# A change to a kernel

A Trainium2 kernel in raw Bass for eight cores. Each change is traced through the code before it is run; then its result is given, and at the end why.

## The inputs

From the reference program:

~~~python
kernel_name = 'mk_hybrid_d1_jaxref_1024_317c5b'
~~~

The reference program's inputs, by name, type and shape, before any split over the cores:

~~~text
L0_attn_a_x: float32 [8, 2048, 1024]
L0_attn_a_q_proj_weight: float32 [1024, 1024]
L0_attn_a_k_proj_weight: float32 [1024, 1024]
L0_attn_a_v_proj_weight: float32 [1024, 1024]
L0_attn_a_o_proj_weight: float32 [1024, 1024]
L0_attn_b_Wq: float32 [1024, 1024]
L0_attn_b_Wv: float32 [1024, 1024]
L0_attn_b_Wg: float32 [1024, 1024]
L0_attn_b_Wo: float32 [1024, 1024]
L0_attn_b_beta: float32 [16]
L0_attn_b_ln_gamma: float32 [1024]
L0_attn_b_ln_beta: float32 [1024]
L0_ffn_gw1: float32 [256, 1024]
L0_ffn_gb1: float32 [256]
L0_ffn_gw2: float32 [8, 256]
L0_ffn_gb2: float32 [8]
L0_ffn_qWm: float32 [1024, 1024]
L0_ffn_qU: float32 [8, 1024, 16]
L0_ffn_qS: float32 [8, 16]
L0_ffn_qV: float32 [8, 16, 1024]
L0_ffn_qb: float32 [1024]
L0_ffn_kWm: float32 [1024, 1024]
L0_ffn_kU: float32 [8, 1024, 16]
L0_ffn_kS: float32 [8, 16]
L0_ffn_kV: float32 [8, 16, 1024]
L0_ffn_kb: float32 [1024]
L0_ffn_vWm: float32 [1024, 1024]
L0_ffn_vU: float32 [8, 1024, 16]
L0_ffn_vS: float32 [8, 16]
L0_ffn_vV: float32 [8, 16, 1024]
L0_ffn_vb: float32 [1024]
L0_ffn_oWm: float32 [1024, 1024]
L0_ffn_oU: float32 [8, 1024, 16]
L0_ffn_oS: float32 [8, 16]
L0_ffn_oV: float32 [8, 16, 1024]
L0_ffn_ob: float32 [1024]
~~~

## The kernel

This version passes the check below. Parts that the changes do not touch are left out, as marked.

~~~python
import numpy as np
import ml_dtypes
import concourse.bass as bass
import concourse.mybir as mybir
from concourse.bass_utils import run_bass_kernel_spmd
F32 = mybir.dt.float32
BF16 = mybir.dt.bfloat16
AF = mybir.ActivationFunctionType
ALU = mybir.AluOpType
AX = mybir.AxisListType
D = 1024
T = 2048
ND = 8
NT = 16
NP = 8
DH = 64
CH = 512
EPS = 1e-5
ASCALE = float(DH) ** -0.5
NRING = 6
FFN = ("f1", "f2")
class Grp:
    def __init__(self, kind, L, args, n, w, by="v", source=None):
        self.kind, self.L, self.args = kind, L, args
        self.n, self.w, self.by, self.source = n, w, by, source
        self.done_k = None
        self.f = self.rel = self.bank = None
        self.before = None
class Cyc:
    def __init__(self, g, tk, last):
        self.g, self.tk, self.last = g, tk, last
        self.tiles = []
        self.pv = self.dn = None
class Att:
    def __init__(self, L, h, p, n):
        self.L, self.h, self.p = L, h, p
        self.n = n
        self.gi = None
class Plan:
    def __init__(self):
        self.steps = []
        self.at = {}
# ... lines 43 to 51 left out
        self.norms = []
    def step(self, *a):
        self.steps.append(a)
    def count(self, name, key=None, n=1):
        self.cnt[name] = self.cnt.get(name, 0) + n
        if key is not None:
            self.at[key] = self.cnt[name]
        return self.cnt[name]
    def delay(self, d, key, *a):
        self.later.append((self.tick + d, key, a))
    def flush(self, upto=None, key=None):
        keep = []
        for due, k, a in self.later:
            if (upto is not None and due <= upto) or (key is not None and k == key):
                self.special(a)
            else:
                keep.append((due, k, a))
        self.later = keep
    def special(self, a):
# ... lines 71 to 75 left out
        if a[0] == "ln2":
            L, t = a[1:]
            if L in ("a", "b"):
                self.count("pr", ("pr", L, t))
                self.step("pr", L, t)
            if t + 3 < NT:
                self.xl(L, t + 3)
    def advance(self):
        self.tick += 1
        self.flush(upto=self.tick)
    def begin(self, grp):
        bank = self.banks[self.turn % len(self.banks)]
        self.turn += 1
        grp.bank = bank
        grp.before = self.bank_user.get(bank)
        self.bank_user[bank] = grp
        self.nf += 1
        grp.f = self.nf
        self.at[("f", grp.kind, grp.L) + grp.args] = grp.f
    def atoms(self, grp, i0, i1):
        if i0 == 0:
            if grp.kind == "T":
                self.flush(key=("ln", grp.L, grp.args[0]))
            self.begin(grp)
        self.step("F", grp, i0, i1)
        if i1 == grp.n:
            if grp.by == "v":
                self.nv += 1
                grp.rel = self.nv
                self.at[("v", grp.kind, grp.L) + grp.args] = grp.rel
            else:
                self.na += 1
                grp.rel = self.na
                self.at[("a", grp.kind, grp.L) + grp.args] = grp.rel
            self.step("fe", grp)
            self.after(grp)
    def after(self, grp):
        L, k, a = grp.L, grp.kind, grp.args
        if k == "K":
            self.count("sq", ("sqk", L) + a)
# ... lines 116 to 122 left out
        elif k == "O" and a[1] == 1:
            t = a[0]
            self.step("xs", L, t)
            if L != "f2":
                self.norm(L, t)
            elif t + 3 < NT:
                self.xl(L, t + 3)
        elif k == "EV" and a[1] == 1:
# ... lines 131 to 134 left out
        elif k in ("EK", "EQ") and a[-1] == 1:
            self.raw_next(L, grp.rel)
    def raw_next(self, L, rel):
        if self.raws[L]:
            self.step("rl", L, self.raws[L].pop(0), "evicted", rel)
    def xl(self, L, t):
        if L in FFN:
            self.count("ob", ("ob", L, t))
        self.step("xl", L, t)
    def norm(self, L, t):
        self.count("ln1", ("ln1", L, t))
        self.step("ln1", L, t)
        self.delay(1, ("ln", L, t), "rs", L, t)
        self.delay(2, ("ln", L, t), "ln2", L, t)
    def dense(self, items):
        for it in items:
            if isinstance(it, Grp):
                self.atoms(it, 0, it.n)
                self.advance()
            else:
                self.do(it)
    def do(self, st):
        self.step(*st)
    def snap(self):
        return (self.nf, self.nv, self.na)
def build_plan():
    P = Plan()
    def o_items(L, tiles, by="v"):
        out = []
        for i, t in enumerate(tiles):
            if t == 0:
                out += [("xl", L, x) for x in range(3)]
            out.append(Grp("O", L, (t, 0), ND, 1.0))
            if L != "f2" and i > 1:
                out.append(Grp("T", L, (tiles[i - 2],), ND, 0.35, by))
            out.append(Grp("O", L, (t, 1), ND, 1.0))
        if L != "f2":
            out += [Grp("T", L, (x,), ND, 0.35, by) for x in tiles[-2:]]
        return out
    def f_pre(L):
        done = ("f", "Q", "a", 1, NP - 1, 1) if L == "f1" else ("f", "bg", "b", 3, 7)
        for key in ("Uv", "Uk", "Uq", ("V", 6), ("V", 7)):
            P.step("rl", L, key, "projected", done)
        P.step("vb", L, done)
    def kq_items(L, h, p, k_ch):
        out = []
        ek, eq = [], []
        if L in FFN:
            if k_ch and p + 1 < NP:
                ek = [Grp("EK", L, (p + 1, i), 4, 0.35) for i in range(2)]
# ... lines 185 to 193 left out
        nq = Grp("NQ", L, (h, p), 2, 1.0, source=qs[1])
        for g in nk + [nq]:
            P.at[("nid", g.kind, L) + g.args] = len(P.norms)
            P.norms.append(g)
        if len(ks) == 4:
            out += ks[:3] + [nk[0], ks[3]] + ek[:1] + [qs[0]] + ek[1:] + [nk[1], qs[1], nq] + eq
        elif len(ks) == 2:
            out += ks + [qs[0], nk[0], qs[1], nq]
        else:
            out += qs + [nq] + eq
        return out
    def do(st):
        if st[0] == "xl":
            P.xl(st[1], st[2])
        elif st[0] == "wl":
            P.count("wl" + st[2], st)
            P.step("wl", st)
        elif st[0] == "f_pre":
            f_pre(st[1])
        else:
            P.step(*st)
    P.do = do
    def needs(g):
        k, L, a = g.kind, g.L, g.args
        if k in ("K", "Q") and L in FFN:
            return [("E" + k, L) + ((a[0], 1) if k == "K" else (a[0], a[1], 1))]
        if k == "K" and a[1] >= 2 or k == "Q" and a[0] == 1:
            return [("T", "x", NT - 1)]
        if k == "EK":
            return [("K", L, a[0] - 1, 3)]
        if k == "EQ":
            return [("Q", L, 0, NP - 1, 1) if a[:2] == (1, 0) else ("Q", L, a[0], a[1] - 1, 1)]
        if k == "V":
            return [("T", "x", a[0])]
        if k == "T" and L != "x":
            return [("O", L, a[0] + 2, 0) if a[0] < 6 else ("O", L, 7, 1)]
        return []
    def attention(L, h, jobs):
        P.banks, P.turn = [7], 0
        P.step("att_on", P.nv, P.na)
        if h == 1:
            P.at[("base", L)] = P.nf
        causal = L == "a"
        cyc = []
        for p in range(NP):
            n = 8 * h + 8 if causal else NT
            g = Att(L, h, p, n)
            P.ng += 1
            g.gi = P.ng
            P.at[("att", L, h, p)] = g.gi
            for tk in range(n):
                c = Cyc(g, tk, tk == n - 1)
                for cl in range(2):
                    j = tk - 8 * h - 4 * cl
                    s = 128 * j if causal and j > 0 else 0
                    if s < CH:
                        P.nt += 1
                        c.tiles.append((cl, s, causal and j >= 0, P.nt))
                P.ncy += 1
                c.pv = P.ncy
                P.at[("cyc", P.nt)] = c
                for (_, _, _, ti) in c.tiles:
                    P.at[("tile", ti)] = c
                cyc.append(c)
        per = len(cyc) // NP
        queue, pre = [], []
        for items, by in jobs:
            for it in items:
                if isinstance(it, Grp):
                    late = 6 if it.kind in ("EK", "EQ") else 0
                    queue.append((it, min(by * per - 2 + late, len(cyc) - 1), (by - 1) * per, pre))
                    pre = []
                else:
                    pre.append(it)
        rest = pre
        wleft = [sum(it.w * it.n for it, b, _, _ in queue if b <= k) for k in range(len(cyc))]
        done_w = 0.0
        credit = 0.0
        cur, ai = None, 0
        def ready(e, k):
            it, early = e[0], e[2]
            if it.kind == "Q" and k < early:
                return False
            if it.source is not None:
                return it.source.done_k is not None and k >= it.source.done_k + 2
            return all(("f",) + key in P.at for key in needs(it))
        def run(e, k, a1):
            nonlocal cur, ai, done_w, credit
            it = e[0]
            if cur is None:
                for st in e[3]:
                    P.do(st)
                cur, ai = e, 0
            P.atoms(it, ai, a1)
            credit -= (a1 - ai) * it.w
            done_w += (a1 - ai) * it.w
            ai = a1
            if ai == it.n:
                it.done_k = k
                queue.remove(e)
                cur, ai = None, 0
        def first(k, small):
            for e in queue:
                if (e[0].n * e[0].w <= 3.0) == small:
                    if not ready(e, k):
                        return None
                    return e
            return None
        def fill(k, wide):
            e = cur
            if e is None and credit > (3.0 if wide else 6.0):
                e = first(k, False)
            if e is None and credit > 0:
                e = first(k, True)
            if e is not None:
                run(e, k, e[0].n)
        def overdue(k):
            while cur is not None or any(e[1] <= k for e in queue):
                e = cur or next(e for e in queue if e[1] <= k)
                run(e, k, e[0].n)
        pend = []
        def close(c):
            P.nd += 1
            for x in pend:
                x.dn = P.nd
            P.step("D", list(pend))
            pend.clear()
            if not c.last:
                return
            if h == 1 and L == "a" and c.g.p < 6:
                P.step("rl", "f1", ("V", c.g.p), "scored", c.pv)
            if h == 1 and L == "f1":
                P.step("bw", c.g.p, c.pv)
            P.flush(key="gn")
            P.step("ge", c.g, c)
            P.count("cx", ("cx", L, h, c.g.p))
            for i in range(10):
                P.delay(1 + i * min(c.g.n - 2, 10) // 10, "gn", "gn", c.g, i)
        def values(k):
            P.step("PV", cyc[k])
            pend.append(cyc[k])
        for k, c in enumerate(cyc):
            P.step("S", c)
            P.step("E", c)
            if any(m for _, _, m, _ in c.tiles):
                for (_, _, m, ti) in c.tiles:
                    if m:
                        P.count("mk", ("mk", ti))
                P.step("mk", c)
            rate = 0.0
            for k2 in range(k, len(cyc)):
                need = wleft[k2] - done_w
                if need > 0:
                    rate = max(rate, need / (k2 - k + 1))
            credit = min(credit, 10.0) + rate
            if k % 2:
                fill(k, True)
            elif k > 0:
                wide = rate > 4.5
                values(k - 2)
                if wide:
                    fill(k, True)
                values(k - 1)
                if not wide:
                    fill(k, False)
                close(cyc[k - 1])
                if wide:
                    fill(k, True)
            if any(e[1] <= k for e in queue):
                overdue(k)
            P.advance()
        values(len(cyc) - 2)
        values(len(cyc) - 1)
        close(cyc[-1])
        P.flush(key="gn")
        overdue(len(cyc))
        for st in rest:
            P.do(st)
    def second_half(L, k_ch):
        out = o_items(L, list(range(8)))
        at_ = [i for i, g in enumerate(out) if isinstance(g, Grp) and g.kind == "O" and g.args[1] == 0]
        jobs = [(kq_items(L, 1, 1, k_ch), 1)]
        if L == "a":
            out.insert(at_[NP - 2], ("f_pre", "f1"))
        for p in range(2, NP):
            jobs.append((out[at_[p - 2] if p > 2 else 0:at_[p - 1]] + kq_items(L, 1, p, k_ch), p))
        jobs.append((out[at_[NP - 2]:], NP))
        attention(L, 1, jobs)
    P.banks, P.turn = [7, 0, 1, 2, 3], 0
    do(("wl", "a", "K", 0, 0))
    do(("wl", "a", "Q", 0, 0))
    for t in range(3):
        P.xl("x", t)
    def do_x(st):
        if st[0] == "norm":
            P.norm("x", st[1])
        else:
            do(st)
    P.do = do_x
    kq = {(g.kind,) + g.args: g for g in kq_items("a", 0, 0, (0, 1)) if isinstance(g, Grp)}
    items = [("norm", 0), ("norm", 1)]
    for t in range(8):
# ... lines 396 to 404 left out
    P.flush(upto=P.tick + 5)
    late = {}
    for t in range(8, NT):
        x = [Grp("T", "x", (8,), ND, 0.35)] if t == 8 else []
        if t < NT - 2:
            x += [("norm", t + 2)]
        if t + 1 < NT:
            x.append(Grp("T", "x", (t + 1,), ND, 0.35))
        late[t] = x + [Grp("V", "a", (t, 0), ND, 1.0), Grp("V", "a", (t, 1), ND, 1.0)]
    jobs = []
    for p in range(2, NP):
        with_p = [8, 9] if p == 2 else [p + 7]
        x = kq_items("a", 0, p, (0, 1))
        for t in with_p:
            x = x[:4] + late[t] + x[4:] if t == with_p[-1] else late[t] + x
        jobs.append((x, p))
    jobs.append((late[NT - 1] + kq_items("a", 1, 0, (2, 3)), NP))
    attention("a", 0, jobs)
    P.flush(upto=P.tick + 5)
    do(("wl", "a", "O", 0, 0))
    second_half("a", (2, 3))
    P.flush(upto=P.tick + 5)
    def o_dense(L, tiles):
        its = o_items(L, tiles, "a")
        for g in its[:4]:
            P.atoms(g, 0, ND - 1)
        for g in its[:4]:
            P.atoms(g, ND - 1, ND)
            P.advance()
        P.dense(its[4:])
        P.flush(upto=P.tick + 5)
    def tail(L):
        P.banks, P.turn = [7, 0, 1, 2, 3], 0
        P.step("att_off", P.nt, P.nv)
        o_dense(L, list(range(8, NT)))
    def ffn(L):
        seq = [x for p in range(NP) for x in (("K", 0, p), ("Q", 0, p))] + [("Q", 1, 0), ("Q", 1, 1)]
        for p in range(1, NP):
            if p + 1 < NP:
                seq.append(("Q", 1, p + 1))
        P.raws[L] = seq
        if L == "f2":
            f_pre(L)
        P.step("f_load", L, P.ncy, P.nd)
# ... lines 449 to 465 left out
        items += [Grp("EQ", L, (0, 0, i), 4, 0.35) for i in range(2)]
        for m in range(NT):
            items += [Grp("V", L, (m, j), ND, 1.0) for j in range(2)]
        eo = [[Grp("EO", L, (blk, j), 1, 1.0) for j in range(2)] for blk in range(ND)]
        for it in kq_items(L, 0, 0, (0, 1, 2, 3)):
            items.append(it)
            if it.kind in ("K", "Q") and eo:
                items += eo.pop(0)
        for x in eo:
            items += x
        P.dense(items)
        P.flush(upto=P.tick + 5)
        jobs = []
        for p in range(1, NP):
            jobs.append((kq_items(L, 0, p, (0, 1, 2, 3)), p))
        jobs.append((kq_items(L, 1, 0, ()), NP))
        attention(L, 0, jobs)
        P.flush(upto=P.tick + 5)
        second_half(L, ())
        P.flush(upto=P.tick + 5)
    def b_layer():
# ... lines 487 to 489 left out
        P.banks, P.turn = [7, 0, 1, 2, 3, 4, 5, 6], 0
        def bap(c, d):
            P.count("ba", ("ba", c, d))
            P.step("bap", c, d)
        for c in range(4):
            o = {}
            if c >= 1:
                its = o_items("b", list(range(4 * c - 4, 4 * c)))
                n_o = [i for i, g in enumerate(its) if isinstance(g, Grp) and g.kind == "O" and g.args[1] == 0]
                o = {3: its[:n_o[1]], 4: its[n_o[1]:n_o[2]], 6: its[n_o[2]:n_o[3]], 7: its[n_o[3]:]}
            for d in range(ND):
# ... lines 501 to 506 left out
            if c == 3:
                for blk in range(6):
                    P.step("rl", "f2", ("V", blk), "projected", ("f", "bq", "b", 3, 7))
            P.dense([Grp("bs", "b", (c, 0), ND, 1.0), Grp("bs", "b", (c, 1), ND, 1.0)])
            P.step("bst", c)
# ... lines 512 to 521 left out
    def b_tail():
        o_dense("b", list(range(12, NT)))
# ... lines 524 to 528 left out
def _mk_consts():
    identb = np.eye(128, dtype=np.float32).astype(ml_dtypes.bfloat16)
    ones = np.ones((128, 128), dtype=ml_dtypes.bfloat16)
    p = np.arange(128)[:, None]
    f = np.arange(128)[None, :]
    tri = (f >= p).astype(np.float32)
    tri2 = np.concatenate([tri, tri], axis=1).astype(ml_dtypes.bfloat16)
    selp = np.zeros((128, 8), dtype=np.float32)
    for q in range(128):
        selp[q, q // 16] = 1.0
    return dict(IDENTB=identb, ONES=ones, TRI=tri2, SELP=selp)
ARENA = {"x": ("XB", None), "a": ("XA", "XB"), "f1": ("XB", "XA"),
         "b": ("XA", "XB"), "f2": ("XB", "XA")}
NEXT = {"x": "a", "a": "f1", "f1": "b", "b": "f2"}
SRC = {"x": "xin", "a": "xin", "f1": "Xs", "b": "Xs", "f2": "Xs"}
DST = {"a": "Xs", "f1": "Xs", "b": "Xs", "f2": "y"}
class Eng:
    def __init__(self, eng):
        self.e = eng
        self.seen = {}
    def wait_ge(self, sem, v):
        if v and v > self.seen.get(sem.name, 0):
            self.seen[sem.name] = v
            self.e.wait_ge(sem, v)
def build_program():
    nc = bass.Bass("TRN2", target_bir_lowering=False)
    P = build_plan()
    at = P.at
    dr = {}
    def din(name, shape, dtype=F32):
        dr[name] = nc.dram_tensor(name, shape, dtype, kind="ExternalInput")
# ... lines 560 to 583 left out
    dr["y"] = nc.dram_tensor("y", [T, D], F32, kind="ExternalOutput")
    dr["Xs"] = nc.dram_tensor("Xs", [T, D], F32, kind="Internal")
    def sb(name, shape, dt):
        return nc.alloc_sbuf_tensor(name, shape, dt)
    XA = sb("XA", [128, 16384], BF16)
    XB = sb("XB", [128, 16384], BF16)
    KT = sb("KT", [128, 16384], BF16)
    VT = sb("VT", [128, 16384], BF16)
    W1 = sb("W1", [128, 8192], BF16)
    ARE = {"XA": XA, "XB": XB}
    IDENTB = sb("IDENTBs", [128, 128], BF16)
    ONES = sb("ONESs", [128, 128], BF16)
    TRI = sb("TRIs", [128, 256], BF16)
    SELP = sb("SELPs", [128, 8], F32)
    CST = sb("CST", [128, 64], F32)
    FBQ, FBK = CST[:, 0:8], CST[:, 8:16]
    GB1, GB2 = CST[:, 16:18], CST[:, 18:26]
    FS = CST[:, 26:30]
    BETA, GAM, BET = CST[:, 30:38], CST[:, 38:46], CST[:, 46:54]
    EPSC = CST[:, 54:55]
    GW2 = sb("GW2s", [128, 16], F32)
    LAM = sb("LAM", [128, 8], F32)
    CAR = sb("CAR", [128, 8], F32)
    SM = sb("SM", [128, 96], F32)
    PWR = sb("PWR", [128, 2], F32)
    NEGC = sb("NEGC", [128, 16], F32)
    KMX = sb("KMX", [128, 32], F32)
    ONESF = sb("ONESF", [128, 1], F32)
    STT = [sb(f"STT{i}", [128, 12], F32) for i in range(2)]
    MV = [sb(f"MV{i}", [128, 2], F32) for i in range(2)]
    RSD = [sb(f"RSD{i}", [128, 2], F32) for i in range(2)]
    MISC = sb("MISC", [128, 29 * 1024], BF16)
    mo = [0]
    def misc(n):
        a = MISC[:, mo[0]:mo[0] + n]
        mo[0] += n
        return a
    RING = [misc(1024) for _ in range(NRING)]
    QT = [misc(1024) for _ in range(2)]
    KS = misc(1024)
    QS = misc(1024)
    RAWB = [misc(2048) for _ in range(2)]
    RAW = [a.bitcast(F32) for a in RAWB]
    LVT = {x: misc(1024) for x in "kqv"}
    LU = {x: misc(1024) for x in "kqv"}
    LVT["o"], LU["o"] = LVT["v"], LU["v"]
    SQ = misc(2048)
    DN = misc(1024).bitcast(F32)
    PVF = [misc(1024).bitcast(F32) for _ in range(2)]
    RB = [misc(1024).bitcast(F32) for _ in range(2)]
    OB = misc(2048).bitcast(F32)
# ... lines 635 to 637 left out
    ACC = {"a": MISC[:, 17408:19456].bitcast(F32), "b": MISC[:, 20480:22528].bitcast(F32)}
    YB = [[MISC[:, i * 4096 + d * 512:i * 4096 + (d + 1) * 512] for d in range(ND)]
          for i in range(2)]
    YQ = [MISC[:, 8192 + d * 512:8192 + (d + 1) * 512] for d in range(ND)]
    ST = [MISC[:, 12288 + i * 1024:12288 + (i + 1) * 1024].bitcast(F32) for i in range(2)]
    BM = [MISC[:, 14336 + i * 1024:14336 + (i + 1) * 1024].bitcast(F32) for i in range(4)]
    Z1 = [MISC[:, 18432 + i * 1024:18432 + (i + 1) * 1024].bitcast(F32) for i in range(2)] + PVF
    GT = [[VT[:, 8192 + i * 4096 + d * 512:8192 + i * 4096 + (d + 1) * 512]
           for d in range(ND)] for i in range(2)]
    BW = {"bv": KT[:, 0:8192], "bq": KT[:, 8192:16384], "bg": VT[:, 0:8192]}
    PSD = [nc.alloc_psum_tensor(f"psd{i}", [128, 1024], F32) for i in range(2)]
    PSX = [nc.alloc_psum_tensor(f"psx{i}", [128, 512], F32) for i in range(4)]
    BK = [PSD[0][:, 0:512], PSD[0][:, 512:1024], PSD[1][:, 0:512], PSD[1][:, 512:1024],
          PSX[0][:], PSX[1][:], PSX[2][:], PSX[3][:]]
    PVB = [BK[4], BK[5]]
    DENB = BK[6]
    def xcol(name, dt, t0, n):
        o = (t0 // 1024) * 8192 + dt * 1024 + t0 % 1024
        return ARE[name][:, o:o + n]
    def xt(L, dt, t0, n):
        return xcol(ARENA[L][0], dt, t0, n)
    def ctx(L, dt, t0, n):
        return xcol(ARENA[L][1], dt, t0, n)
    def scratch(L, t):
        if L == "x":
            return XB, 8192
        if L == "b" and t < 8:
            return XB, 8192
        return ARE[ARENA[L][0]], 0
    def xo(L, t):
        a, base = scratch(L, t)
        base += (t % 3) * 2048
        return a[:, base:base + 2048].bitcast(F32)
    def xn(L, t):
        a, base = scratch(L, t)
        base += 6144 + (t % 2) * 1024
        return a[:, base:base + 1024]
# ... lines 675 to 678 left out
    vFE, vGE, vCX, vLN, vXN, vPR, vGT, vBS, vBA, vSF = (
        sem("v_grp"), sem("v_pvout"), sem("v_ctx"), sem("v_stat"), sem("v_xn"), sem("v_pool"),
        sem("v_gate"), sem("v_bst"), sem("v_bap"), sem("v_self"))
# ... lines 682 to 686 left out
           "Q": [sem("d_wq0"), sem("d_wq1")]}
# ... lines 688 to 699 left out
    NCO = 16 * len(consts)
    dv = {}
    n = {"xl": [0] * 3, "xs": [0] * 3}
    for st in P.steps:
# ... lines 704 to 719 left out
    for st in P.steps:
# ... lines 721 to 731 left out
    def rawplace(L, s_):
        if s_ < 2:
            return RAW[s_]
        if s_ < 5:
            o = 8192 + (s_ - 2) * 2048
            return ARE[ARENA[L][1]][:, o:o + 2048].bitcast(F32)
        return KT[:, (s_ - 5) * 2048:(s_ - 4) * 2048].bitcast(F32)
    def raw(key):
        return rawplace(key[0], rawslot[key])
    def vbias(L):
        return ARE[ARENA[L][1]][:, 8192 + 3 * 2048:16384].bitcast(F32)
    NGV, NGA = 16, 3
    def gate_v(L, n_):
        return (at[("gate", L)] - 1) * NGV + n_
    with nc.Block("main") as blk:
        @blk.tensor
        def _(t_):
# ... lines 749 to 751 left out
            def operands(g):
                L, a, k = g.L, g.args, g.kind
                if g.before is not None:
                    if g.before.by == "v":
                        t.wait_ge(vFE, g.before.rel)
                    else:
                        t.wait_ge(aGE, g.before.rel)
                if k in ("V", "K", "Q", "bv", "bq", "bg"):
                    prev = {"a": "x", "f1": "a", "b": "f1", "f2": "b"}[L]
                    hi = {"V": lambda: a[0], "K": lambda: 4 * a[1] + 3,
                          "Q": lambda: 8 * a[0] + 4 * a[2] + 3}.get(k, lambda: 4 * a[0] + 3)()
# ... lines 763 to 774 left out
                elif k in ("K", "Q"):
                    if L in FFN:
                        e = "E" + k
                        key = ("v", e, L, a[0], 1) if k == "K" else ("v", e, L, a[0], a[1], 1)
# ... lines 779 to 811 left out
            def atom(g, i):
                L, a, k, o = g.L, g.args, g.kind, BK[g.bank]
                st, sp = i == 0, i == g.n - 1
                if k == "V":
# ... lines 816 to 818 left out
                if k == "K":
                    p, ch = a
                    w = KS if L in FFN else KS2[(at[("wl", L, "K", ch // 2, p)] - 1) % 2]
                    return mm(o, w[:, i * 128:(i + 1) * 128], xt(L, i, ch * CH, CH), start=st, stop=sp)
                if k == "Q":
                    h, p, cl = a
                    w = QS if L in FFN else QS2[(at[("wl", L, "Q", h, p)] - 1) % 2]
                    return mm(o, w[:, i * 128:(i + 1) * 128],
                              xt(L, i, h * 1024 + cl * CH, CH), start=st, stop=sp)
                if k in ("NK", "NQ"):
                    b = (at[("nid", k, L) + a] % 2) * 1024 + i * CH
                    return mm(o, ONES[:], SQ[:, b:b + CH], start=st, stop=sp)
                if k == "EV" or k == "EO":
                    b, j = a
                    x = "v" if k == "EV" else "o"
                    return mm(o, LVT[x][:, b * 128:(b + 1) * 128], LU[x][:, j * 512:(j + 1) * 512],
                              start=st, stop=sp)
                if k == "EK" or k == "EQ":
                    x = "k" if k == "EK" else "q"
                    p = a[0] if k == "EK" else a[1]
                    b = 4 * a[-1] + i
                    return mm(o[:, i * 128:(i + 1) * 128], LVT[x][:, b * 128:(b + 1) * 128],
                              LU[x][:, p * 128:(p + 1) * 128], start=True, stop=True)
                if k == "O":
                    tt, j = a
# ... lines 844 to 857 left out
            for st in P.steps:
                if st[0] == "F":
# ... lines 860 to 862 left out
                    for i in range(st[2], st[3]):
                        if g.kind in ("bv", "bq", "bg") and g.args[0] == 0 and i == 0:
                            if g.kind == "bg":
                                t.wait_ge(dBG, 16 * ND)
                            else:
                                t.wait_ge(dBW[g.args[1]], 32)
                        if g.kind == "O" and g.L == "b":
                            t.wait_ge(vBA, at[("ba", g.args[0] // 4, i)])
                        elif g.kind == "O" and i == ND - 1:
                            t.wait_ge(vCX, at[("cx", g.L, g.args[0] // 8, NP - 1)])
                        ins = atom(g, i)
                    if st[3] == g.n:
                        ins.then_inc(sFL, 1)
                elif st[0] == "att_on":
                    t.wait_ge(vFE, st[1])
                    t.wait_ge(aGE, st[2])
                elif st[0] == "att_off":
                    t.wait_ge(aEX, st[1])
                    t.wait_ge(vFE, st[2])
                elif st[0] == "b_begin":
                    t.wait_ge(vCX, at[("cx", "f1", 1, NP - 1)])
                elif st[0] == "S":
                    c = st[1]
                    g = c.g
                    L, h, p = g.L, g.h, g.p
                    t.wait_ge(vFE, at[("v", "Q", L, h, p, 1)])
                    t.wait_ge(vFE, at[("v", "K", L, p, c.tk // 4)])
                    ks = KT[:, p * 2048 + c.tk * 128:p * 2048 + (c.tk + 1) * 128]
                    q = QT[g.gi % 2]
                    for (cl, s, _, ti) in c.tiles:
                        if ti > 2:
                            t.wait_ge(aEX, ti - 2)
                        pd = PSD[(ti - 1) % 2]
                        mm(pd[:, s:CH], ks[0:64, :], q[0:64, cl * CH + s:(cl + 1) * CH],
                           start=True, stop=True, tile_position=(0, 0))
                        mm(pd[:, CH + s:2 * CH], ks[64:128, :], q[64:128, cl * CH + s:(cl + 1) * CH],
                           start=True, stop=True, tile_position=(64, 0)).then_inc(sSC, 1)
                elif st[0] == "PV":
                    c = st[1]
                    g = c.g
                    if c.tk == 0:
                        t.wait_ge(vGE, g.gi - 1)
                        t.wait_ge(vFE, max(at[("v", "V", g.L, m, j)]
                                           for m in range(g.n) for j in range(2)))
                    va = VT[:, c.tk * 1024 + g.p * 128:c.tk * 1024 + (g.p + 1) * 128]
                    for (cl, s, msk, ti) in c.tiles:
                        t.wait_ge(aEX, ti)
                        if msk:
                            t.wait_ge(gMK, at[("mk", ti)])
                        r = RING[(ti - 1) % NRING]
                        lastk = c.tk == g.n - 1 - (4 if (g.L == "a" and cl == 0) else 0)
                        mm(PVB[cl][0:64, s:CH], va[:, 0:64], r[:, s:CH],
                           start=(c.tk == 0), stop=lastk, tile_position=(0, 0))
                        ins = mm(PVB[cl][64:128, s:CH], va[:, 64:128], r[:, CH + s:2 * CH],
                                 start=(c.tk == 0), stop=lastk, tile_position=(0, 64))
                    ins.then_inc(sPV, 1)
                elif st[0] == "D":
                    for c in st[1]:
                        g = c.g
                        for (cl, s, _, ti) in c.tiles:
                            r = RING[(ti - 1) % NRING]
                            lastk = c.tk == g.n - 1 - (4 if (g.L == "a" and cl == 0) else 0)
                            for hd in range(2):
                                q0 = 64 * cl + 32 * hd
                                ins = mm(DENB[q0:q0 + 32, s:CH], ONES[:, 0:32],
                                         r[:, hd * CH + s:(hd + 1) * CH],
                                         start=(c.tk == 0), stop=lastk, tile_position=(0, q0))
                    ins.then_inc(sDN, 1)
                elif st[0] == "gate":
                    L = st[1]
                    src = "a" if L == "f1" else "b"
                    t.wait_ge(dGL, 32 * at[("gl", L)])
                    t.wait_ge(vFE, st[2])
                    t.wait_ge(aGE, st[3])
                    t.wait_ge(vGE, st[4])
                    t.wait_ge(vSF, 2)
                    t.wait_ge(gPR, at[("pr", src, NT - 1)])
                    for dt in range(ND):
                        ins = mm(BK[4][:, 16 + dt:17 + dt], ACC[src][:, dt * 128:(dt + 1) * 128], ONESF[:],
                                 start=True, stop=True)
                    ins.then_inc(sGA, 1)
                    t.wait_ge(vGT, gates[0] * NGV + 1)
                    for i in range(2):
                        for dt in range(ND):
                            ins = mm(BK[4][:, i:i + 1], GW1[:, dt * 256 + i * 128:dt * 256 + (i + 1) * 128],
                                     SM[:, dt:dt + 1], start=(dt == 0), stop=(dt == ND - 1))
                    ins.then_inc(sGA, 1)
                    t.wait_ge(aGT, gates[0] * NGA + 2)
                    for i in range(2):
                        ins = mm(BK[5][:, 0:8], SM[:, 8 + i:9 + i].broadcast_to([128, 128]),
                                 GW2[:, i * 8:(i + 1) * 8], start=(i == 0), stop=(i == 1))
                    ins.then_inc(sGA, 1)
                    gates[0] += 1
        @blk.scalar
        def _(s_):
            s = Eng(s_)
            gates = [0]
            nself = [0]
            s_.dma_start(IDENTB[:], dr["IDENTB"][:]).then_inc(dID, 16)
# ... lines 962 to 964 left out
            for st in P.steps:
                if st[0] == "E":
# ... lines 967 to 969 left out
                    sc = ASCALE if g.L == "a" else 1.0
                    col = (g.gi - 1) % 16
                    for (cl, q0, _, ti) in c.tiles:
                        s.wait_ge(sSC, ti)
                        if ti > NRING:
                            o = at[("tile", ti - NRING)]
                            s.wait_ge(sPV, o.pv)
                            s.wait_ge(sDN, o.dn)
                        pd = PSD[(ti - 1) % 2][:].rearrange("p (a n) -> p a n", a=2)[:, :, q0:CH]
                        r = RING[(ti - 1) % NRING].rearrange("p (a n) -> p a n", a=2)[:, :, q0:CH]
                        s_.activation(r, pd, AF.Exp, bias=NEGC[:, col:col + 1],
                                      scale=sc).then_inc(aEX, 1)
                elif st[0] == "fe" and st[1].by == "a":
                    g = st[1]
                    L, a = g.L, g.args
                    s.wait_ge(sFL, g.f)
                    if g.kind == "T":
                        nx = NEXT[L]
                        src = BK[g.bank].bitcast(BF16).rearrange("p (a n) -> p a n", a=ND)
# ... lines 989 to 991 left out
                        s_.copy(dst, src).then_inc(aGE, 1)
                    elif g.kind == "bg":
                        c, d = a
                        if c >= 2:
# ... lines 996 to 1020 left out
                elif st[0] == "gate":
                    L = st[1]
# ... lines 1023 to 1030 left out
        def _(v_):
# ... lines 1032 to 1036 left out
            def chain(ins):
                nself[0] += 1
                ins.then_inc(vSF, 1)
            def join():
                v.wait_ge(vSF, nself[0])
            chain(v_.memset(EPSC, EPS))
            chain(v_.memset(ONESF[:], 1.0))
            for st in P.steps:
                if st[0] == "att_on":
                    v.wait_ge(dCO, NCO)
                if st[0] == "fe" and st[1].by == "v":
                    g = st[1]
                    L, a, k, o = g.L, g.args, g.kind, BK[g.bank]
                    v.wait_ge(sFL, g.f)
                    if k == "V":
                        m, j = a
                        dst = VT[:, m * 1024 + j * 512:m * 1024 + (j + 1) * 512]
                        if L in FFN:
                            v.wait_ge(dGL, 32 * at[("gl", L)])
                            ins = v_.tensor_add(dst, o, vbias(L)[:, j * 512:(j + 1) * 512])
                        else:
                            ins = v_.tensor_copy(dst, o)
                    elif k == "K":
                        p, ch = a
                        dst = KT[:, p * 2048 + ch * CH:p * 2048 + (ch + 1) * CH]
                        if L in FFN:
                            ins = v_.tensor_scalar(dst, o, FBK[:, p:p + 1], None, ALU.add)
                        else:
                            ins = v_.tensor_copy(dst, o)
                    elif k == "Q":
                        h, p, cl = a
                        dst = QT[at[("att", L, h, p)] % 2][:, cl * CH:(cl + 1) * CH]
                        if L in FFN:
                            ins = v_.tensor_scalar(dst, o, FBQ[:, p:p + 1], ASCALE, ALU.add, ALU.mult)
                        else:
                            ins = v_.tensor_copy(dst, o)
                    elif k == "NK":
# ... lines 1074 to 1076 left out
                        else:
                            chain(v_.reduce_max(KMX[:, 13:14], o, AX.X))
                            join()
                            ins = v_.tensor_tensor(KMX[:, p:p + 1], KMX[:, p:p + 1], KMX[:, 13:14],
                                                   ALU.max)
                    elif k == "NQ":
                        h, p = a
# ... lines 1084 to 1099 left out
                    elif k == "O":
                        tt, j = a
                        if L in FFN:
                            v.wait_ge(gOB, at[("ob", L, tt)])
                        v.wait_ge(dXL[tt % 3], dv[("xl", L, tt)])
# ... lines 1105 to 1116 left out
                            init = 0.0
                        else:
                            v.wait_ge(vSF, car_at[d])
                            init = CAR[:, d:d + 1]
                        ins = v_.tensor_tensor_scan(ST[d % 2], LAM[:, d:d + 1].broadcast_to([128, CH]),
                                                    o, init, ALU.mult, ALU.add)
                    elif k == "bq":
                        c, d = a
                        v.wait_ge(vFE, at[("v", "bv", "b", c, d)])
                        if c >= 2:
                            v.wait_ge(sFL, at[("f", "bs", "b", c - 2, 0)])
                        chain(v_.tensor_copy(CAR[:, d:d + 1], ST[d % 2][:, CH - 1:CH]))
                        car_at[d] = nself[0]
                        ins = v_.tensor_tensor(YB[c % 2][d], o, ST[d % 2], ALU.mult)
                    elif k == "bs":
                        c, w = a
                        dst = BM[0] if w == 0 else BM[1]
                        ins = v_.tensor_scalar(dst, o, 1.0 / D, None, ALU.mult)
                    ins.then_inc(vFE, 1)
                elif st[0] == "ge":
                    g, c = st[1], st[2]
                    v.wait_ge(vCX, at[("cx", g.L, g.h, g.p)] - 1)
                    v.wait_ge(sPV, c.pv)
                    v.wait_ge(sDN, c.dn)
                    v_.tensor_copy(PVF[0], PVB[0])
                    v_.tensor_copy(PVF[1], PVB[1])
                    v_.tensor_copy(DN, DENB).then_inc(vGE, 1)
                elif st[0] == "gn":
                    g, i = st[1], st[2]
                    if i < 4:
                        v.wait_ge(vGE, g.gi)
                        d = DN[:, i * 128:(i + 1) * 128]
                        chain(v_.reciprocal(d, d))
                        gn_at[i] = nself[0]
                    elif i < 8:
                        v.wait_ge(vSF, gn_at[3])
                        cl = (i - 4) // 2
                        for q in range(2 * (i % 2), 2 * (i % 2) + 2):
                            q0 = 64 * cl + 32 * (q // 2)
                            ins = v_.tensor_copy(RB[cl][32 * q:32 * q + 32, :], DN[q0:q0 + 32, :])
                        chain(ins)
                        gn_at[i] = nself[0]
                    else:
                        cl = i - 8
                        v.wait_ge(vSF, gn_at[5 + 2 * cl])
                        if g.L in FFN and g.h == 0 and g.p == 0:
                            for tt in (13, 14, 15):
                                v.wait_ge(dXS[tt % 3], dv[("xs", "a" if g.L == "f1" else "b", tt)])
                        ins = v_.tensor_mul(ctx(g.L, g.p, g.h * 1024 + cl * CH, CH), PVF[cl], RB[cl])
                        if cl == 1:
                            ins.then_inc(vCX, 1)
                elif st[0] == "ln1":
                    _, L, tt = st
                    if L == "x":
                        v.wait_ge(dXL[tt % 3], dv[("xl", L, tt)])
# ... lines 1172 to 1219 left out
                elif st[0] == "gate":
                    L = st[1]
                    base = gates[0] * NGV
                    nv_ = [base]
                    def gi_(ins):
                        nv_[0] += 1
                        ins.then_inc(vGT, 1)
                    def gj():
                        v.wait_ge(vGT, nv_[0])
# ... lines 1229 to 1232 left out
                    gj()
                    gi_(v_.max(SM[:, 24:32], SM[:, 16:24]))
                    gj()
                    gi_(v_.tensor_scalar(SM[:, 31:32], SM[:, 24:25], -1.0, None, ALU.mult))
# ... lines 1237 to 1256 left out
                elif st[0] == "o_load" and st[1] in FFN:
                    L = st[1]
# ... lines 1259 to 1263 left out
        def _(g_):
# ... lines 1265 to 1269 left out
            for st in P.steps:
# ... lines 1271 to 1313 left out
                if st[0] == "wl":
# ... lines 1315 to 1322 left out
                    elif x == "O":
                        g.wait_ge(sFL, at[("f", "V", "a", NT - 1, 1)])
                        g_.dma_start(W1[:].rearrange("q (i j) -> q i j", i=ND),
                                     dr["aWo"][:].rearrange("(i q) j -> q i j", q=128)
# ... lines 1327 to 1338 left out
                elif st[0] == "sq":
# ... lines 1340 to 1350 left out
                    if nid >= 2:
                        g.wait_ge(sFL, P.norms[nid - 2].f)
                    o = (nid % 2) * 1024 + i * CH
                    g_.tensor_mul(SQ[:, o:o + CH], src, src).then_inc(gSQ, 1)
                elif st[0] == "mk":
                    g.wait_ge(dCO, NCO)
                    for (cl, s0, m, ti) in st[1].tiles:
                        if m:
                            g.wait_ge(aEX, ti)
                            r = RING[(ti - 1) % NRING].rearrange("p (a n) -> p a n", a=2)[:, :, s0:s0 + 128]
                            g_.tensor_mul(r, r, TRI[:].rearrange("p (a n) -> p a n", a=2)
# ... lines 1362 to 1367 left out
                elif st[0] == "f_load":
                    L = st[1]
# ... lines 1370 to 1373 left out
                elif st[0] == "o_load" and st[1] in FFN:
                    L = st[1]
                    g.wait_ge(sFL, at[("f", "EV", L, ND - 1, 1)])
                    g_.dma_start(LVT["o"], dr["fVTo"][:]).then_inc(dOL, 16)
                elif st[0] == "o_load":
                    g.wait_ge(sFL, at[("f", "O", "f1", NT - 1, 1)])
                    g_.dma_start(W1[:].rearrange("q (i j) -> q i j", i=ND),
                                 dr["bWo"][:].rearrange("(i q) j -> q i j", q=128)
# ... lines 1382 to 1396 left out
        def _(p_):
            p = Eng(p_)
            for st in P.steps:
# ... lines 1400 to 1423 left out
                elif st[0] == "f_load":
                    L = st[1]
# ... lines 1426 to 1459 left out
def host_inputs(inp):
    c = np.ascontiguousarray
    def a(name):
        return np.asarray(inp[name], dtype=np.float32)
    def slices(w):
        return c(w.reshape(8, 128, 8, 128).transpose(0, 3, 2, 1).reshape(8, 128, 1024))
# ... lines 1466 to 1483 left out
    d["fbv"] = c(np.tile(a("L0_ffn_vb").reshape(1, D), (128, 1)))
    d["fbo"] = c(np.tile(a("L0_ffn_ob").reshape(1, D), (128, 1)))
# ... lines 1486 to 1488 left out
    d["gb2"] = c(np.tile(a("L0_ffn_gb2").reshape(1, 8), (128, 1)))
# ... lines 1490 to 1493 left out
def kernel(**inp):
    shared = host_inputs(inp)
    x = np.asarray(inp["L0_attn_a_x"])
    nc = build_program()
    in_maps = []
    for b in range(8):
        m = dict(shared)
        m["xin"] = np.ascontiguousarray(x[b])
        in_maps.append(m)
    res = run_bass_kernel_spmd(nc, in_maps, core_ids=list(range(8)))
    out = np.stack([np.asarray(r["y"]) for r in res.results], axis=0)
    return np.ascontiguousarray(out.astype(np.float32))
~~~

## The check

Each version is built for the chip and then run in the instruction-level simulator with its race detector on. The run must end, and the outputs must be finite and agree with the reference within bounds. A version can fail by a data race, a semaphore race, a deadlock, NaN or inf, wrong values, a read of memory that it has not written, or a refusal by the build. The simulator fills memory that was never written with NaN and refuses most reads of bytes that still belong to an earlier tile. The race detector takes semaphore waits and drains, with what follows from them, as order. Queue order serves between TensorE's matmuls and transposes, except in the row-tile case below; on another engine it does not order a compute instruction's write after an earlier compute instruction's read, whatever the distance. It also counts as data races, when nothing orders them, two engines on one PSUM bank and 32-partition quadrant, reads included; two matmuls from different row tiles of one tiling mode into one bank and quadrant; and two Pool instructions in which different Q7 cores both read or both write the same 16 partitions, the cores being counted from each operand's start partition. A wait on an engine's compute instruction covers its earlier compute instructions. Most reads of SBUF or PSUM bytes last written under another tensor's name are refused, padding included.

## Change 1, to the kernel above

~~~diff
--- before.py
+++ after.py
@@ -215,16 +215,25 @@
     P.do = do
     def needs(g):
         k, L, a = g.kind, g.L, g.args
-        if k in ("K", "Q") and L in FFN:
-            return [("E" + k, L) + ((a[0], 1) if k == "K" else (a[0], a[1], 1))]
-        if k == "K" and a[1] >= 2 or k == "Q" and a[0] == 1:
-            return [("T", "x", NT - 1)]
+        if k in ("K", "Q"):
+            out = []
+            nid = P.at["nid", "N" + k, L, a[0], a[1] // 2 if k == "K" else a[1]]
+            if nid >= 2:
+                n = P.norms[nid - 2]
+                out.append((n.kind, n.L) + n.args)
+            if L in FFN:
+                out.append(("E" + k, L) + ((a[0], 1) if k == "K" else (a[0], a[1], 1)))
+            elif k == "K" and a[1] >= 2 or k == "Q" and a[0] == 1:
+                out.append(("T", "x", NT - 1))
+            return out
         if k == "EK":
             return [("K", L, a[0] - 1, 3)]
         if k == "EQ":
             return [("Q", L, 0, NP - 1, 1) if a[:2] == (1, 0) else ("Q", L, a[0], a[1] - 1, 1)]
         if k == "V":
             return [("T", "x", a[0])]
+        if k == "O" and a[1] == 1 and 2 <= a[0] < 8 and L != "f2":
+            return [("T", L, a[0] - 2)]
         if k == "T" and L != "x":
             return [("O", L, a[0] + 2, 0) if a[0] < 6 else ("O", L, 7, 1)]
         return []
@@ -299,14 +308,22 @@
                         return None
                     return e
             return None
-        def fill(k, wide):
+        def fill(k, rate):
+            nonlocal credit
             e = cur
-            if e is None and credit > (3.0 if wide else 6.0):
+            if e is None and credit > 1.5:
                 e = first(k, False)
             if e is None and credit > 0:
                 e = first(k, True)
-            if e is not None:
-                run(e, k, e[0].n)
+            if e is None and credit > 0:
+                e = first(k, False)
+            if e is None:
+                return
+            it = e[0]
+            i = ai if cur is not None else 0
+            left = it.n - i
+            want = max(1, round(credit / it.w))
+            run(e, k, it.n if rate > 4.5 or left <= want + 1 else i + max(2, want))
         def overdue(k):
             while cur is not None or any(e[1] <= k for e in queue):
                 e = cur or next(e for e in queue if e[1] <= k)
@@ -329,41 +346,33 @@
             P.count("cx", ("cx", L, h, c.g.p))
             for i in range(10):
                 P.delay(1 + i * min(c.g.n - 2, 10) // 10, "gn", "gn", c.g, i)
-        def values(k):
-            P.step("PV", cyc[k])
-            pend.append(cyc[k])
         for k, c in enumerate(cyc):
-            P.step("S", c)
             P.step("E", c)
+            rate = 0.0
+            for k2 in range(k, len(cyc)):
+                need = wleft[k2] - done_w
+                if need > 0:
+                    rate = max(rate, need / (k2 - k + 1))
+            credit = min(credit, 6.0) + rate
+            P.step("S", c, 0)
+            fill(k, rate)
+            if any(e[1] <= k for e in queue):
+                overdue(k)
+            if len(c.tiles) == 2:
+                P.step("S", c, 1)
             if any(m for _, _, m, _ in c.tiles):
                 for (_, _, m, ti) in c.tiles:
                     if m:
                         P.count("mk", ("mk", ti))
                 P.step("mk", c)
-            rate = 0.0
-            for k2 in range(k, len(cyc)):
-                need = wleft[k2] - done_w
-                if need > 0:
-                    rate = max(rate, need / (k2 - k + 1))
-            credit = min(credit, 10.0) + rate
-            if k % 2:
-                fill(k, True)
-            elif k > 0:
-                wide = rate > 4.5
-                values(k - 2)
-                if wide:
-                    fill(k, True)
-                values(k - 1)
-                if not wide:
-                    fill(k, False)
-                close(cyc[k - 1])
-                if wide:
-                    fill(k, True)
-            if any(e[1] <= k for e in queue):
-                overdue(k)
+            if k > 0:
+                P.step("PV", cyc[k - 1])
+                pend.append(cyc[k - 1])
+                if len(pend) == 2:
+                    close(cyc[k - 1])
             P.advance()
-        values(len(cyc) - 2)
-        values(len(cyc) - 1)
+        P.step("PV", cyc[-1])
+        pend.append(cyc[-1])
         close(cyc[-1])
         P.flush(key="gn")
         overdue(len(cyc))
@@ -889,7 +898,7 @@
                     t.wait_ge(vFE, at[("v", "K", L, p, c.tk // 4)])
                     ks = KT[:, p * 2048 + c.tk * 128:p * 2048 + (c.tk + 1) * 128]
                     q = QT[g.gi % 2]
-                    for (cl, s, _, ti) in c.tiles:
+                    for (cl, s, _, ti) in c.tiles[st[2]:st[2] + 1]:
                         if ti > 2:
                             t.wait_ge(aEX, ti - 2)
                         pd = PSD[(ti - 1) % 2]
@@ -901,11 +910,12 @@
                     c = st[1]
                     g = c.g
                     if c.tk == 0:
-                        t.wait_ge(vGE, g.gi - 1)
                         t.wait_ge(vFE, max(at[("v", "V", g.L, m, j)]
                                            for m in range(g.n) for j in range(2)))
                     va = VT[:, c.tk * 1024 + g.p * 128:c.tk * 1024 + (g.p + 1) * 128]
                     for (cl, s, msk, ti) in c.tiles:
+                        if c.tk == 0 and g.gi > 1:
+                            t.wait_ge(vGE, 3 * (g.gi - 1) - 2 + cl)
                         t.wait_ge(aEX, ti)
                         if msk:
                             t.wait_ge(gMK, at[("mk", ti)])
@@ -917,6 +927,8 @@
                                  start=(c.tk == 0), stop=lastk, tile_position=(0, 64))
                     ins.then_inc(sPV, 1)
                 elif st[0] == "D":
+                    if st[1][0].tk == 0 and st[1][0].g.gi > 1:
+                        t.wait_ge(vGE, 3 * (st[1][0].g.gi - 1))
                     for c in st[1]:
                         g = c.g
                         for (cl, s, _, ti) in c.tiles:
@@ -934,7 +946,7 @@
                     t.wait_ge(dGL, 32 * at[("gl", L)])
                     t.wait_ge(vFE, st[2])
                     t.wait_ge(aGE, st[3])
-                    t.wait_ge(vGE, st[4])
+                    t.wait_ge(vGE, 3 * st[4])
                     t.wait_ge(vSF, 2)
                     t.wait_ge(gPR, at[("pr", src, NT - 1)])
                     for dt in range(ND):
@@ -1138,13 +1150,13 @@
                     v.wait_ge(vCX, at[("cx", g.L, g.h, g.p)] - 1)
                     v.wait_ge(sPV, c.pv)
                     v.wait_ge(sDN, c.dn)
-                    v_.tensor_copy(PVF[0], PVB[0])
-                    v_.tensor_copy(PVF[1], PVB[1])
+                    v_.tensor_copy(PVF[0], PVB[0]).then_inc(vGE, 1)
+                    v_.tensor_copy(PVF[1], PVB[1]).then_inc(vGE, 1)
                     v_.tensor_copy(DN, DENB).then_inc(vGE, 1)
                 elif st[0] == "gn":
                     g, i = st[1], st[2]
                     if i < 4:
-                        v.wait_ge(vGE, g.gi)
+                        v.wait_ge(vGE, 3 * g.gi)
                         d = DN[:, i * 128:(i + 1) * 128]
                         chain(v_.reciprocal(d, d))
                         gn_at[i] = nself[0]
~~~

### Trace

1. The diff, hunk by hunk.
 - `needs`: K/Q also require the norm group two ids back. O(t,1) for 2 ≤ t < 8 requires T(t-2).
 - `fill`: new credit thresholds, and a group may be issued in part in bank 7.
 - Cycle loop: E is emitted before S. S is split per tile, with fill and overdue between the halves. PV(k-1) is issued every cycle, and D once `pend` holds two.
 - PE "S": slices `c.tiles[st[2]:st[2] + 1]`.
 - PE "PV"/"D"/"gate" and vector "ge"/"gn": vGE counts three per attention instead of one, over banks 4, 5, 6 and PVF, DN.

2. New key in `needs`. `P.at["nid", "N" + k, L, a[0], ...]` must match `("nid", g.kind, L) + g.args`. For Q the arguments are (h,p,cl), and NQ is built with `(h, p)`: match. For K the key is (p, ch//2). The construction of NK is in the left-out part of `kq_items`. With four chunks the list uses `nk[0]` and `nk[1]`, one per pair of chunks, which agrees with ch//2, but the arguments themselves are not shown. All jobs are built before `attention` runs, so the keys exist by then.

3. Can the stricter readiness stall the planner? If `first` returns None, `overdue` still runs the queue in order at the deadline. Queue order puts norm nid-2 ahead of the K/Q of nid: nk0, nk1, nq of one p, then nk0 of the next, two back being nk1. T(t-2) stands between O(t,0) and O(t,1), and T(t-2) needs O(t,0), so there is no circle. T(6) needs O(7,1), and O(7,1) needs T(5), which needs O(7,0). This closes.

4. Does O(t,0) find its input loaded? `xl(L, t + 3)` comes from `ln2` of t. O(t-1,1) precedes O(t,0) and requires T(t-3), whose `atoms` call flushes ("ln", L, t-3). So xl(t) precedes O(t,0) in the step list, and the new condition helps here. For f2, xl comes directly after O.

5. Partial groups. Take n=8, w=1, credit 2.5: want=2 and left=8 > 3, so atoms 0..2 are issued. Take want=1, left=3: `i + max(2, want)` leaves one atom. Take left=2: the group finishes. The end never exceeds n. `start` is true only for i==0 (K, Q). EK/EQ use start=True per disjoint 128-column block and accumulate nothing, so clearing bits does no harm. `cur` prevents a second group from entering bank 7 in the middle. The scores between parts go to banks 0-3, and PV/D to 4-6, which are other zero regions. The TensorE entry line at 860-862 is left out, but `o_dense` already issues 0..7 and 7..8 as separate F steps.

6. E before S: does ACT block something PE needs first? E(k) waits sSC for tiles 2k+1 and 2k+2. PE S(k,0) waits aEX 2k-1 and S(k,1) waits aEX 2k, both from E(k-1). Trip k=0: tiles 1 and 2 have no wait. Trip k=1: S waits aEX 1 and 2. Fill groups between the halves wait for vFE, gSQ or vCX, among others, and the attention jobs use by="v". The placement of "rs" is left out. If it were on ACT, it would have to precede E(k) for a T in that same cycle.
 For paced fill it does: norm(t) is queued at O(t,1), "rs" comes at that cycle's `advance`, and T(t) needs O(t+2,0), cycles later. For T(7), T(6) lies between. An overdue burst holding both O(7,1) and T(7) could put "rs" behind E(k). Rate is computed to finish by the deadline, so at the last slot only about one cycle's work remains. The engine is unseen, so this stays a residual risk.

7. Ring reuse. E(k) writes slots of tiles at most three cycles back (6 slots, 2 tiles per cycle). k=3 (odd): tile 7 needs tile 1, cycle 0, whose D closed at k=2. k=4: tile 9 needs tile 3, cycle 1, also closed at k=2. In general k odd needs the pair (k-3,k-2), closed at k-1, and k even needs (k-4,k-3), closed at k-2. These D steps precede S(k,0). Cycles with one tile only lengthen the distance. No deadlock, and waits on `o.pv` and `o.dn` order the overwrite.

8. Pair closing. n is 8 or 16, always even, so an attention's last cycle has an odd index and is the second of `pend`. k=1 issues PV0, k=2 issues PV1 and closes cyc[1]. At the end, k=len-1 issues PV(len-2), then PV(last) follows and `close(cyc[-1])`. Every cycle gets one PV and one dn, and `cyc.last` is never missed.

9. S slicing. Causal cycles with tk ≥ 8h+4 have only cl=1, at index 0. `S c 0` takes it, and S c 1 is issued only for `len(c.tiles) == 2`. Each tile increments sSC once, in ti order, as E expects. The two row tiles of one score write different banks, as the `CH + s` slice shows.

10. vGE counts. After attention gi-1 the total is 3(gi-1). The PVB[0] copy gives 3(gi-1)-2 and PVB[1] gives 3(gi-1)-1. PE waits `3 * (g.gi - 1) - 2 + cl`: gi=2 gives 1 for bank 4 and 2 for bank 5. At tk=0 both cl tiles exist (s=0). D waits 3 before the first write of bank 6, and `st[1][0].tk == 0` catches it since pairs are aligned. Vector may read bank 5 while PE writes bank 4: the Trainium skill's PSUM page makes the collision rule bank × quadrant, so different banks are safe. `gn` waits 3*gi, covering PVF, DN and earlier copies. The gate waits `3 * st[4]`. Only the vector engine increments it, so no semaphore race appears. The remaining left-out lines cannot be checked for vGE.

11. Is `ge` reachable before PE needs it? At k=g0, PV(g0-1), D and ge are listed. PV(g0) comes at k=g0+1. ge waits vCX of the preceding attention, whose gn steps were flushed before it. No cycle.

12. QT reuse. Q for attention p is held until k ≥ (p-1)*per, after every S of p-2 in PE order. Its eviction waits sFL, which covers those reads. Q, NQ and K carry deadline p*per-2, before E and S at p*per. Masks: mk(k) follows S(k,1), and PV(k) comes a cycle later, waiting gMK.

13. Weighing. No printed line gives a fault. The riskiest access is the first PV of an attention overwriting banks 4 and 5 while the vector still copies. It is closed by `t.wait_ge(vGE, 3 * (g.gi - 1) - 2 + cl)` and the D wait for bank 6. The residual risk is a deadlock through unseen ACT work behind E, or a hidden vGE wait. The forecast is a pass.

Verdict before the run: it passes the check (chance of passing: 75 in 100).

### Result

The version passed the check.

## Why change 1 passed

A near version deadlocked:

~~~text
DeadlockException: Deadlock detected!
simulate(): machine quiescent with 5 timeline(s) still parked — deadlock:
  Core 0: PE waits for PL, PL waits for PE.
  Core 0: PE is stuck at I-812 (EventSemaphore, just before kernel.py:915): g_mask (Sem119) is 20 and must be >= 21. PL I-24199 (TensorTensor, kernel.py:1364) would add 1, but comes 3 instructions after I-24196, where PL is stuck; 107 more instructions would add to it.
  Core 0: PL is stuck at I-24196 (EventSemaphore, just before kernel.py:1357): t_grp (Sem103) is 58 and must be >= 60. PE I-825 (Matmult, kernel.py:817) would add 1, but comes 13 instructions after I-812, where PE is stuck; 781 more instructions would add to it.
[cut]
~~~

From that version to this one:

~~~diff
--- before.py
+++ after.py
@@ -216,8 +216,15 @@
     def needs(g):
         k, L, a = g.kind, g.L, g.args
-        if k in ("K", "Q") and L in FFN:
-            return [("E" + k, L) + ((a[0], 1) if k == "K" else (a[0], a[1], 1))]
-        if k == "K" and a[1] >= 2 or k == "Q" and a[0] == 1:
-            return [("T", "x", NT - 1)]
+        if k in ("K", "Q"):
+            out = []
+            nid = P.at["nid", "N" + k, L, a[0], a[1] // 2 if k == "K" else a[1]]
+            if nid >= 2:
+                n = P.norms[nid - 2]
+                out.append((n.kind, n.L) + n.args)
+            if L in FFN:
+                out.append(("E" + k, L) + ((a[0], 1) if k == "K" else (a[0], a[1], 1)))
+            elif k == "K" and a[1] >= 2 or k == "Q" and a[0] == 1:
+                out.append(("T", "x", NT - 1))
+            return out
         if k == "EK":
             return [("K", L, a[0] - 1, 3)]
@@ -226,4 +233,6 @@
         if k == "V":
             return [("T", "x", a[0])]
+        if k == "O" and a[1] == 1 and 2 <= a[0] < 8 and L != "f2":
+            return [("T", L, a[0] - 2)]
         if k == "T" and L != "x":
             return [("O", L, a[0] + 2, 0) if a[0] < 6 else ("O", L, 7, 1)]
@@ -340,9 +349,4 @@
         for k, c in enumerate(cyc):
             P.step("E", c)
-            if any(m for _, _, m, _ in c.tiles):
-                for (_, _, m, ti) in c.tiles:
-                    if m:
-                        P.count("mk", ("mk", ti))
-                P.step("mk", c)
             rate = 0.0
             for k2 in range(k, len(cyc)):
@@ -357,4 +361,9 @@
             if len(c.tiles) == 2:
                 P.step("S", c, 1)
+            if any(m for _, _, m, _ in c.tiles):
+                for (_, _, m, ti) in c.tiles:
+                    if m:
+                        P.count("mk", ("mk", ti))
+                P.step("mk", c)
             if k > 0:
                 P.step("PV", cyc[k - 1])
~~~

The weakest place is the Pool queue, which runs both the squares and the mask multiplies. The square for norm `nid` waits `g.wait_ge(sFL, P.norms[nid - 2].f)`. `first(k, small)` searches large and small groups separately, and a norm is held until `it.source.done_k + 2`. A large K or Q can therefore be issued ahead of an older norm.

In the near version PL is parked with `t_grp` at 58, needing 60. Counting the shown lines puts that instruction at the `SQ` multiply. PE is parked with `g_mask` at 20, needing 21, and the mask multiply is 3 instructions behind the parked wait. The next group end, which would make 59, lies 13 instructions beyond PE's own stop, and the awaited 60th comes later still. By count, mask 21 is p=2, tk=4 of the first causal half, so the stop is likely that `PV`.

`out.append((n.kind, n.L) + n.args)` makes a K or Q unready until norm `nid - 2` has been issued, so in paced fill the square's wait names earlier PE work.

Moving `P.step("mk", c)` behind `S c 1` does not remove this wait. In a two-tile cycle only the first tile is masked, and in a one-tile cycle the mask's tile is also issued by `S c 0`, so the mask never waits for the second score. The move alone is not run. The deciding rule comes from the code: a wait in Pool's in-order queue must not name PE work that PE reaches only after it has waited for something behind that wait.

On a chip. No chip run of this version is shown, and a pass in the simulator leaves that open.

The trace in hindsight. The forecast was right. But the trace never named the ring that the near version met. Step 3 treats the new `needs` entry only as a stall risk and leans on queue order. It does not see that `first(k, small)` lets K or Q pass an older norm, nor that masks queue behind squares on Pool. Step 12 orders `mk(k)` against scores and `gMK` but not against squares.

Step 7 is false in "tiles at most three cycles back": with single-tile causal cycles six tiles reach five cycles back; its conclusion stands. Step 2 (NK arguments) and step 6 ("rs" placement) rested on left-out lines; the pass settles both doubts for this schedule, as well as the hidden vGE wait named in step 13.

To carry over. When a change lets a static scheduler issue groups earlier or out of queue order, check each helper engine's in-order queue: a buffer-reuse wait there must not name a group that the producing engine reaches only after it has waited for unrelated work behind that wait, such as a mask, for that closes a ring.
